# A change to a kernel

A Trainium2 kernel in Tile for eight cores. Each change is traced through the code before it is run; then its result is given, and at the end why.

## The inputs

From the reference program:

~~~python
kernel_name = 'mk_prb_d1_jaxref_r4_c99b77'
~~~

The reference program's inputs, by name, type and shape, before any split over the cores:

~~~text
L0_attn_hidden_states: bfloat16 [4, 2048, 256]
L0_attn_Wq: bfloat16 [256, 256]
L0_attn_bq: bfloat16 [256]
L0_attn_Wk: bfloat16 [256, 256]
L0_attn_bk: bfloat16 [256]
L0_attn_Wv: bfloat16 [256, 256]
L0_attn_bv: bfloat16 [256]
L0_attn_Wo: bfloat16 [256, 256]
L0_attn_bo: bfloat16 [256]
L0_ffn_wg: bfloat16 [256, 16]
L0_ffn_bg: bfloat16 [16]
L0_ffn_w1: bfloat16 [16, 256, 64]
L0_ffn_b1: bfloat16 [16, 64]
L0_ffn_w2: bfloat16 [16, 64, 256]
L0_ffn_b2: bfloat16 [16, 256]
L0_ffn_gamma: bfloat16 [256]
L0_ffn_beta: bfloat16 [256]
~~~

## The kernel

This version passes the check below.

~~~python
import numpy as np
import ml_dtypes
import concourse.bass as bass
from concourse import mybir
BF = mybir.dt.bfloat16
F32 = mybir.dt.float32
F32R = mybir.dt.float32r
I32 = mybir.dt.int32
A = mybir.ActivationFunctionType
OP = mybir.AluOpType
AX = mybir.AxisListType
ET = mybir.EngineType
ALPHA = 3.6
L_LO, L_HI = 1e-30, 1e30
QBS = [(0, 512, range(4)), (512, 256, range(4)), (768, 256, (0, 1)), (768, 128, (2, 3)), (896, 128, (2, 3))]
WIDTH = 1536
def input_shard_spec():
    return {"L0_attn_hidden_states": (("core_a", "core_b"), None, None)}
def _table():
    r = np.arange(128)
    ident = np.eye(128)
    blk = (r[:, None] // 32 == r[None, :] // 32)
    cmask = (r[None, :] == 32 * (r[:, None] // 32) + 16)
    g16 = (r[:, None] % 16 == r[None, :] % 16)
    tri = r[:, None] < r[None, :]
    col16 = (r % 32 == 16)[:, None]
    return np.concatenate([ident, blk, cmask, col16, g16, tri], axis=1).astype(ml_dtypes.bfloat16)
def kernel(tc, ins, outs):
    from contextlib import ExitStack
    with ExitStack() as st:
        st.enter_context(tc.manual_schedule(engines={ET.PE, ET.Activation, ET.DVE, ET.Pool}))
        _body(tc, ins, outs, st)
def _body(tc, ins, outs, st):
    from contextlib import ExitStack
    nc = tc.nc
    names = ["hidden_states", "Wq", "bq", "Wk", "bk", "Wv", "bv", "Wo", "bo"]
    x, Wq, bq, Wk, bk, Wv, bv, Wo, bo = [ins["L0_attn_" + n] for n in names]
    wg, bg, w1, b1, w2, b2, gamma, beta = [
        ins["L0_ffn_" + n] for n in ["wg", "bg", "w1", "b1", "w2", "b2", "gamma", "beta"]]
    out = outs[0]
    GROUPS = [list(range(8))]
    V, S, G, P, Y = nc.vector, nc.scalar, nc.gpsimd, nc.tensor, nc.sync
    tab = nc.inline_tensor(_table(), name="const_tab")
    halves = nc.inline_tensor(np.repeat(np.arange(8) % 2, 128).reshape(8, 128, 1).astype(np.float32), name="half_tab")
    cp = st.enter_context(tc.tile_pool(name="const", bufs=1))
    pm = st.enter_context(tc.psum_pool(name="pm", bufs=1, reuse_waits="tile"))
    qtmp = st.enter_context(tc.tile_pool(name="qtmp", bufs=2, reuse_waits="tile"))
    ph = st.enter_context(tc.tile_pool(name="phase", bufs=1, reuse_waits="tile"))
    pre = ExitStack()
    wp = pre.enter_context(tc.tile_pool(name="wp", bufs=1))
    cols = [0]
    def mm(o, l, r, start, stop, **k):
        cols[0] += r.free_size() * r.partition_size() // 128
        P.matmul(o, lhsT=l, rhs=r, start=start, stop=stop, **k)
    def tr(o, i, idn):
        cols[0] += 128
        P.transpose(o, i, idn)
    pid = nc.sync.partition_id()
    half = nc.sync.snap(pid % 2)
    other = nc.sync.snap(1 - half)
    x_sb = cp.tile([128, 2, 8, 256], BF, name="x_sb")
    xs = x_sb[:].rearrange("p o t d -> p (o t) d")
    xv = x.rearrange("b (h p t) d -> (b h) p t d", h=2, p=128)
    def xload(o, t0):
        hv = half if o == 0 else other
        Y.dma_start(out=x_sb[:, o, t0:t0 + 4], in_=xv[bass.ds(hv, 1)][:, :, t0:t0 + 4, :].rearrange("o p t d -> p (o t) d"))
    consts = cp.tile([128, 641], BF, name="consts")
    wn = {nm: (cp if nm == "o" else wp).tile([128, 2, 256], BF, name="wn_" + nm) for nm in "kqvo"}
    def wload(nm, w, eng):
        eng.dma_start(out=wn[nm][:], in_=w.rearrange("(c p) d -> p c d", p=128))
    w1_bf = wp.tile([128, 2, 16, 64], BF, name="w1_bf")
    S.dma_start(out=consts[:, 0:385], in_=tab[:, 0:385])
    xload(0, 0)
    wload("k", Wk, S)
    wload("q", Wq, S)
    xload(0, 4)
    rows = wp.tile([1, 512], BF, name="rows")
    Y.dma_start(out=rows[:, 0:256], in_=bq.rearrange("(o n) -> o n", o=1))
    wload("v", Wv, Y)
    b1_row = wp.tile([1, 1024], BF, name="b1_row")
    for c in range(2):
        Y.dma_start(out=w1_bf[:, c], in_=w1[:, c * 128:(c + 1) * 128, :].rearrange("e p f -> p e f"))
    xload(1, 0)
    xload(1, 4)
    Y.dma_start(out=b1_row[:], in_=b1.rearrange("(o e) f -> o (e f)", o=1))
    wload("o", Wo, Y)
    Y.dma_start(out=consts[:, 385:641], in_=tab[:, 385:641])
    h_sb = cp.tile([128, 1], F32, name="h_sb")
    Y.dma_start(out=h_sb[:], in_=halves[bass.ds(pid, 1)].rearrange("o p k -> p (o k)"))
    wg_sb = cp.tile([128, 2, 16], BF, name="wg_sb")
    Y.dma_start(out=wg_sb[:], in_=wg.rearrange("(c p) e -> p c e", p=128))
    bv_row = cp.tile([1, 256], BF, name="bv_row")
    Y.dma_start(out=bv_row[:], in_=bv.rearrange("(o n) -> o n", o=1))
    def bcast(ap1d, n, name):
        t = cp.tile([128, n], BF, name=name)
        Y.dma_start(out=t[:], in_=ap1d[:].partition_broadcast(128))
        return t
    bg_b = bcast(bg, 16, "bg_b")
    w2_sb = cp.tile([128, 8, 256], BF, name="w2_sb")
    Y.dma_start(out=w2_sb[:], in_=w2.rearrange("(c two) f d -> (two f) c d", two=2))
    b2_sb = cp.tile([16, 256], BF, name="b2_sb")
    Y.dma_start(out=b2_sb[:], in_=b2[:, :])
    bo_b = bcast(bo, 256, "bo_b")
    ga_b = bcast(gamma, 256, "ga_b")
    be_b = bcast(beta, 256, "be_b")
    ident, blk, cmask = consts[:, 0:128], consts[:, 128:256], consts[:, 256:384]
    g16, tri = consts[:, 385:513], consts[:, 513:641]
    WkT = cp.tile([128, 2, 4, 4, 32], F32R, name="WkT", tag="WkT")
    WqT = cp.tile([128, 2, 4, 4, 32], F32R, name="WqT", tag="WqT")
    WvT = cp.tile([128, 2, 256], F32R, name="WvT")
    WoT = cp.tile([128, 2, 256], BF, name="WoT")
    xn = cp.tile([128, 8, 256], F32R, name="xn")
    xnT = cp.tile([128, 2, 2048], F32R, name="xnT", tag="big")
    v_aug = cp.tile([128, 16, 16, 32], BF, name="v_aug")
    k_aug = [cp.tile([128, 2048], F32R, name=f"k_aug{g}") for g in range(4)]
    q_aug = [cp.tile([128, 1024], F32R, name=f"q_aug{g}") for g in range(4)]
    hT = cp.tile([128, 8, 1024], BF, name="hT")
    kap = cp.tile([128, 4], F32, name="kap")
    bd = cp.tile([128, 4, 128], BF, name="bd")
    cb = cp.tile([128, 4], F32, name="cb")
    bq_pad = cp.tile([128, 4], F32, name="bq_pad")
    b1_sb = cp.tile([128, 8], F32, name="b1_sb")
    col16 = cp.tile([128, 1], F32, name="col16")
    identr = cp.tile([128, 128], F32R, name="identr")
    identf = cp.tile([128, 128], F32, name="identf")
    st6 = cp.tile([128, 16, 6], F32, name="st6")
    mv = cp.tile([128, 16, 2], F32, name="mv")
    rstd = cp.tile([128, 16], F32, name="rstd")
    nmr = cp.tile([128, 16], F32, name="nmr")
    eps = cp.tile([128, 1], F32, name="eps")
    mhalf = cp.tile([128, 4], F32, name="mhalf")
    okall = cp.tile([128, 8, 16], F32, name="okall")
    V.memset(okall[:], 1.0)
    okl = cp.tile([128, 5], F32, name="okl")
    lcp = cp.tile([128, 8, 16], F32, name="lcp")
    w1_sb = wp.tile([128, 2, 1024], F32R, name="w1_sb")
    sq = wp.tile([128, 2, 2, 512], BF, name="sq")
    onec = wp.tile([128, 1], BF, name="onec")
    def misc(dt=F32, n=512):
        return pm.tile([128, n], dt, name="mi", tag="mi")
    def bank2():
        return pm.tile([128, 512], F32, name="av", tag="av")
    def kproj_mm(g, tch, ps):
        for c in range(2):
            mm(ps, WkT[:, c, g].rearrange("p h i -> p (h i)"), xnT[:, c, tch * 512:(tch + 1) * 512], c == 0, c == 1)
    def kproj_ev(g, tch, ps):
        V.tensor_scalar(k_aug[g][:, tch * 512:(tch + 1) * 512], ps, col16[:, 0:1], None, OP.add)
    def qproj_a(g, qh, ps):
        for c in range(2):
            mm(ps, WqT[:, c, g].rearrange("p h i -> p (h i)"), xnT[:, c, qh * 512:(qh + 1) * 512], c == 0, c == 1)
        qs = qproj_ev(g, ps)
        return qs, square(qs, G)
    def qproj_ev(g, ps):
        qs = qtmp.tile([128, 512], F32, name="qs")
        V.tensor_scalar(qs[:], ps, bq_pad[:, g:g + 1], 0.25, OP.add, OP.mult)
        return qs
    def square(qs, eng):
        q2 = qtmp.tile([128, 512], BF, name="q2")
        eng.tensor_tensor(q2[:], qs[:], qs[:], OP.mult)
        return q2
    def qproj_b(g, qh, qs, q2, cps):
        mm(cps, bd[:, g, :], q2[:], True, True)
        V.scalar_tensor_tensor(q_aug[g][:, qh * 512:(qh + 1) * 512], cps, cb[:, g:g + 1], qs[:], OP.add, OP.add)
    with tc.psum_pool(name="pp", bufs=3, reuse_waits="tile") as pp:
        def duo(dt=F32):
            return pp.tile([128, 1024 if dt != BF else 2048], dt, name="duo", tag="duo")
        V.memset(eps[:], 1e-5)
        warm = wp.tile([128, 1], F32, name="warm")
        S.activation(warm[:], eps[:], A.Sqrt)
        zero = wp.tile([128, 512], BF, name="zero")
        V.memset(zero[:], 0.0)
        V.memset(WkT[:].bitcast(F32), 0.0)
        V.memset(WqT[:].bitcast(F32), 0.0)
        V.memset(onec[:], 1.0)
        V.memset(mhalf[:], -0.5)
        phalf = wp.tile([128, 4], F32, name="phalf")
        V.memset(phalf[:], 0.5)
        bqp = wp.tile([1, 4, 4, 32], BF, name="bqp")
        V.memset(bqp[:], 0.0)
        G.memset(v_aug[:, 0:2, :, 16:32], 1.0)
        G.memset(sq[:], 0.0)
        V.tensor_copy(identr[:], ident)
        V.tensor_copy(col16[:], consts[:, 384:385])
        def warmup(n, ps=None):
            ps = ps or misc()
            for _ in range(n):
                mm(ps[:, 0:512], zero[:, 0:128], zero[:], True, True)
        def aggr(t):
            V.bn_aggr(mv[:, t, :], st6[:, t, :])
        def stats(t0, n):
            for t in range(t0, t0 + n):
                V.bn_stats(st6[:, t, :], xs[:, t, :])
                if t > t0:
                    aggr(t - 1)
            aggr(t0 + n - 1)
        def root_own(t0):
            S.activation(rstd[:, t0:t0 + 4], mv[:, t0:t0 + 4, 1], A.Sqrt, bias=eps[:, 0:1])
        def rn_other(t0):
            r4 = rstd[:, t0:t0 + 4]
            G.tensor_scalar(r4, mv[:, t0:t0 + 4, 1], 1e-5, None, OP.add)
            G.tensor_tensor(r4, r4, mhalf[:], OP.pow)
        def norm(eng, dst, t):
            if eng is S:
                S.activation(dst, xs[:, t, :], A.Identity, bias=nmr[:, t:t + 1], scale=rstd[:, t:t + 1])
            else:
                eng.tensor_scalar(dst, xs[:, t, :], mv[:, t, 0:1], rstd[:, t:t + 1], OP.subtract, OP.mult)
        def transp(t0, order):
            tps = [misc()[:].bitcast(F32R), bank2()[:].bitcast(F32R)]
            for j in order:
                for c in range(2):
                    tr(tps[c][:, j * 128:(j + 1) * 128], xn[:, t0 + j, c * 128:(c + 1) * 128], identr[:])
            return [(xnT[:, c, t0 * 128:t0 * 128 + 512], tps[c]) for c in range(2)]
        def wtrans(nm):
            ps = duo(BF)
            for dc in range(2):
                for fc in range(2):
                    tr(ps[:, dc * 256 + fc * 128:dc * 256 + (fc + 1) * 128], wn[nm][:, fc, dc * 128:(dc + 1) * 128], ident)
            src = ps[:, 0:512].rearrange("p (c f) -> p c f", c=2)
            if nm == "v":
                return WvT[:], src
            dst = (WkT if nm == "k" else WqT)[:].rearrange("p c g h i -> p c (g h) i")[:, :, :, 0:16]
            S.copy(dst, src.rearrange("p c (h i) -> p c h i", i=16))
        def expert_mm(ps, c8, qh):
            for c in range(2):
                mm(ps[:, qh * 512:(qh + 1) * 512], w1_sb[:, c, c8 * 128:(c8 + 1) * 128],
                   xnT[:, c, qh * 512:(qh + 1) * 512], c == 0, c == 1)
        def gelu(ps, c8):
            S.activation(hT[:, c8, :], ps[:], A.Gelu, bias=b1_sb[:, c8:c8 + 1])
        def expert_in(c8):
            ps = duo()
            for qh in range(2):
                expert_mm(ps, c8, qh)
            gelu(ps, c8)
        warmup(4)
        wtrans("k")
        wtrans("q")
        warmup(3)
        wv_copy = wtrans("v")
        for i, w in enumerate((WkT, WqT)):
            wv_ = w[:].rearrange("p c g h i -> p c (g h) i")[:, :, :, 0:16]
            G.tensor_tensor(sq[:, i].rearrange("p c (h i) -> p c h i", i=32)[:, :, :, 0:16], wv_, wv_, OP.mult)
        stats(0, 4)
        root_own(0)
        V.bn_stats(st6[:, 4, :], xs[:, 4, :])
        V.tensor_copy(bqp[:, :, :, 0:16], rows[:, 0:256].rearrange("o (g h i) -> o g h i", g=4, h=4))
        V.reciprocal(rstd[:, 0:4], rstd[:, 0:4])
        aggr(4)
        V.scalar_tensor_tensor(nmr[:, 0:4], mv[:, 0:4, 0], -1.0, rstd[:, 0:4], OP.mult, OP.mult)
        for c in range(2):
            G.tensor_copy(w1_sb[:, c], w1_bf[:, c].rearrange("p e f -> p (e f)"))
        norm(S, xn[:, 0], 0)
        norm(V, xn[:, 2], 2)
        norm(V, xn[:, 3], 3)
        norm(S, xn[:, 1], 1)
        S.copy(*wv_copy)
        warmup(3)
        kps = duo()
        for i in range(2):
            for g in range(4):
                for c in range(2):
                    mm(kps[:, i * 4 + g:i * 4 + g + 1], sq[:, i, c, g * 128:(g + 1) * 128], onec[:], c == 0, c == 1)
        for g in range(4):
            mm(kps[:, 16 + g:17 + g], bqp[:, g].rearrange("o h i -> o (h i)"), onec[0:1, :], True, True)
        warmup(3)
        halves_ = transp(0, (0, 2, 3, 1))
        stats(5, 3)
        root_own(4)
        for half_ in halves_:
            S.copy(*half_)
        S.activation(warm[:], eps[:], A.Gelu)
        t1 = wp.tile([128, 4], F32, name="t1")
        t2 = wp.tile([128, 4], BF, name="t2")
        V.tensor_copy(kap[:], kps[:, 0:4])
        V.tensor_copy(bq_pad[:], kps[:, 16:20])
        V.tensor_tensor(t1[:], bq_pad[:], bq_pad[:], OP.mult)
        V.reciprocal(rstd[:, 4:8], rstd[:, 4:8])
        norm(V, xn[:, 4], 4)
        norm(G, xn[:, 7], 7)
        V.tensor_tensor(t1[:], t1[:], kps[:, 4:8], OP.add)
        for t in range(5, 7):
            norm(V, xn[:, t], t)
        V.scalar_tensor_tensor(nmr[:, 4:8], mv[:, 4:8, 0], -1.0, rstd[:, 4:8], OP.mult, OP.mult)
        V.scalar_tensor_tensor(t2[:], t1[:], 0.0625, kap[:], OP.mult, OP.mult)
        vm, qk = duo(), duo()
        mps = vm[:, 512:1024]
        warmup(2, vm)
        qps = qk[:, 0:512]
        for c in range(2):
            mm(qps, WqT[:, c, 0].rearrange("p h i -> p (h i)"), xnT[:, c, 0:512], c == 0, c == 1)
        halves_ = transp(4, (0, 1, 3, 2))
        mm(mps[:, 0:4], blk, t2[:], True, True)
        for c8 in range(8):
            mm(mps[:, 8 + c8:9 + c8], b1_row[:, c8 * 128:(c8 + 1) * 128], onec[0:1, :], True, True)
        e0 = duo()
        expert_mm(e0, 0, 0)
        S.copy(*halves_[0])
        V.tensor_copy(*halves_[1])
        expert_mm(e0, 0, 1)
        V.tensor_copy(b1_sb[:], mps[:, 8:16])
        mu = wp.tile([128, 4], F32, name="mu")
        V.tensor_scalar(mu[:], mps[:, 0:4], 1e-12, None, OP.max)
        G.tensor_tensor(mu[:], mu[:], phalf[:], OP.pow)
        gelu(e0, 0)
        expert_in(1)
        qs = qproj_ev(0, qps)
        q2 = square(qs, V)
        expert_in(2)
        rmu = wp.tile([128, 4], F32, name="rmu")
        V.reciprocal(rmu[:], mu[:])
        V.tensor_scalar(cb[:], mu[:], col16[:, 0:1], -0.5 * ALPHA, OP.mult, OP.mult)
        V.scalar_tensor_tensor(rmu[:], rmu[:], -0.5 * ALPHA, kap[:], OP.mult, OP.mult)
        for g in range(4):
            V.tensor_scalar(bd[:, g, :], cmask, rmu[:, g:g + 1], None, OP.mult)
        xo = ph.tile([128, 8, 256], F32R, name="xo", tag="base")
        stats(8, 4)
        rn_other(8)
        for c8 in range(3, 8):
            expert_in(c8)
        ps = misc()
        qproj_b(0, 0, qs, q2, ps[:])
        ps = duo()[:, 0:512]
        kproj_mm(0, 0, ps)
        kproj_ev(0, 0, ps)
        for t0, vps in ((0, bank2()), (2, misc())):
            for j in range(2):
                for c in range(2):
                    mm(vps[:, j * 256:(j + 1) * 256], xnT[:, c, (t0 + j) * 128:(t0 + j + 1) * 128], WvT[:, c, :], c == 0, c == 1)
            V.tensor_copy(v_aug[:, t0:t0 + 2, :, 0:16], vps[:].rearrange("p (t h i) -> p t h i", t=2, i=16))
        stats(12, 4)
        rn_other(12)
        for t in range(2, 16, 2):
            G.memset(v_aug[:, t:t + 2, :, 16:32], 1.0)
        for t in range(12, 16):
            norm(G, xo[:, t - 8], t)
        G.tensor_copy(identf[:], ident)
        G.tensor_tensor(nmr[:, 8:16], mv[:, 8:16, 0], rstd[:, 8:16], OP.mult)
        G.tensor_scalar(nmr[:, 8:16], nmr[:, 8:16], -1.0, None, OP.mult)
    pre.close()
    pS = st.enter_context(tc.psum_pool(name="pS", bufs=2, reuse_waits="tile"))
    prb = st.enter_context(tc.tile_pool(name="prb", bufs=4, reuse_waits="tile"))
    osb = st.enter_context(tc.tile_pool(name="osb", bufs=2, reuse_waits="tile"))
    lp = st.enter_context(tc.tile_pool(name="late", bufs=1, reuse_waits="tile"))
    base = ph.tile([128, 8, 256], F32, name="base", tag="base")
    send = lp.tile([128, 8 * 256 + 16], BF, name="send")
    onq = lp.tile([128, 8, 256], BF, name="onq")
    G.memset(onq[:], 0.0)
    maskT = ph.tile([16, 1024], BF, name="maskT")
    def pack(qbs):
        banks = []
        for bi, (q0, w, gs) in enumerate(qbs):
            r = 512 // w
            for g in gs:
                for k0 in range(0, 16, r):
                    for h in range(4):
                        banks.append([(bi, g, k0 + j, h, j * w, w, q0) for j in range(r)])
        chunks = []
        for i in range(0, len(banks), WIDTH // 512):
            part_ = banks[i:i + WIDTH // 512]
            ch = [(u[:4] + (512 * n + u[4],) + u[5:], u[4]) for n, b_ in enumerate(part_) for u in b_]
            ch.sort(key=lambda e: (e[0][0], e[0][1], e[1]))
            chunks.append(([e[0] for e in ch], 512 * len(part_)))
        return chunks
    def normalise(q0, w, g, o):
        nt, t0 = w // 128, q0 // 128
        ps = misc(F32R)
        for t in range(nt):
            tr(ps[:, t * 128:(t + 1) * 128], o[:, t * 128:(t + 1) * 128], identr[:])
        pv = ps[:, 0:w].rearrange("p (t h i) -> p t h i", t=nt, h=4).bitcast(F32)
        lv = lcp[:, t0:t0 + nt, 4 * g:4 * g + 4]
        rl = osb.tile([128, 4, 4], F32, name="rl")
        V.tensor_scalar(lv, pv[:, :, :, 16], 1e-35, None, OP.max)
        V.reciprocal(rl[:, 0:nt], lv)
        dst = onq[:, t0:t0 + nt, g * 64:(g + 1) * 64].rearrange("p t (h i) -> p t h i", h=4)
        V.tensor_tensor(dst, pv[:, :, :, 0:16], rl[:, 0:nt].unsqueeze(3).to_broadcast([128, nt, 4, 16]), OP.mult)
        if q0 + w < 1024 or g < 3:
            within(okall[:, t0:t0 + nt, 4 * g:4 * g + 4], lv)
    def within(ok, lv):
        V.tensor_scalar(ok, lv, L_HI, None, OP.is_le)
        V.scalar_tensor_tensor(ok, lv, L_LO, ok, OP.is_ge, OP.mult)
    def attention(qbs, lanes, done):
        chunks = pack(qbs)
        av, left = {}, {}
        hist = []
        urgent, held, heavy = [], [], [False]
        quads = {}
        def collect(ch, p):
            for (bi, g, kt, h, c, w, q0) in ch[0]:
                quads.setdefault((bi, g, kt), []).append((h, p, c, w))
        def avs(i, drain=False):
            summed = 0
            for key in sorted(k for k in quads if len(quads[k]) == 4):
                bi, g, kt = key
                if (bi, g) not in av:
                    av[bi, g] = pm.tile([128, 512], F32, name="av", tag="av")
                    left[bi, g] = 16
                first, last = left[bi, g] == 16, left[bi, g] == 1
                for h, p, c, w in sorted(quads.pop(key), key=lambda e: e[0]):
                    mm(av[bi, g][32 * h:32 * h + 32, 0:w], v_aug[:, kt, 4 * g + h, :], p[:, c:c + w],
                       first, last, tile_position=(0, 32 * h))
                left[bi, g] -= 1
                summed += 1
                if last:
                    o = osb.tile([128, 512], F32R, name="o")
                    V.tensor_copy(o[:, 0:w], av[bi, g][:, 0:w])
                    urgent.append((i, bi, g, o))
                    if not drain:
                        state["quads"] = summed
                        return True
            state["quads"] = summed
        def step(i):
            if held:
                if next(held[0]) != "hold":
                    held.pop()
                return
            if urgent and urgent[0][0] < i:
                _, bi, g, o = urgent.pop(0)
                q0, w, _ = qbs[bi]
                normalise(q0, w, g, o)
                done(bi, g)
                return
            if i <= 20 or not (lanes[1] or lanes[0]):
                order = (0, 1)
            elif i % 2 and lanes[0]:
                order = (0, 1)
            elif state["heavy"]:
                order = () if i % 4 else (1,)
            else:
                order = (1, 0)
            for ln in order:
                while lanes[ln]:
                    try:
                        if next(lanes[ln][0]) == "hold":
                            held.append(lanes[ln][0])
                        return
                    except StopIteration:
                        lanes[ln].pop(0)
        spare = 0
        for i, ch in enumerate(chunks):
            s = pS.tile([128, WIDTH], F32, name="s")
            for n in (min(spare, 512), spare - 512):
                if n > 0:
                    mm(s[:, 0:n], w2_sb[:, 0, 0:128], w2_sb[:, 0:2].rearrange("p c d -> p (c d)")[:, 0:n], True, True)
            for (bi, g, kt, h, c, w, q0) in ch[0]:
                mm(s[:, c:c + w], k_aug[g][32 * h:32 * h + 32, kt * 128:(kt + 1) * 128],
                   q_aug[g][32 * h:32 * h + 32, q0:q0 + w], True, True, tile_position=(32 * h, 0))
            p = prb.tile([128, WIDTH], BF, name="p")
            S.activation(p[:, :ch[1]], s[:, :ch[1]], A.Exp)
            hist.append((ch, p))
            if len(hist) > 2:
                collect(*hist.pop(0))
            waits = avs(i)
            if i == 0:
                continue
            if i == 1:
                ps = bank2()
                for _ in range(4):
                    mm(ps[:], w2_sb[:, 0, 0:128], w2_sb[:, 0:2].rearrange("p c d -> p (c d)"), True, True)
            c0 = cols[0]
            step(i)
            heavy[0] = cols[0] - c0 >= 800
            spare = max(0, ((1024 if waits else 768) if i < 150 else 704) - cols[0] + c0)
        while hist:
            collect(*hist.pop(0))
        avs(len(chunks), True)
        while urgent or any(lanes):
            step(len(chunks) + 1)
    def fill_v(t0):
        ps = misc()
        for j in range(2):
            for c in range(2):
                mm(ps[:, j * 256:(j + 1) * 256], xnT[:, c, (t0 + j) * 128:(t0 + j + 1) * 128], WvT[:, c, :], c == 0, c == 1)
        V.tensor_copy(v_aug[:, t0:t0 + 2, :, 0:16], ps[:].rearrange("p (t h i) -> p t h i", t=2, i=16))
    def fill_k(tch):
        ps = misc()
        kproj_mm(0, tch, ps[:])
        kproj_ev(0, tch, ps[:])
    def fill_x(t0, c):
        ps = misc(F32R)
        for j in range(4):
            tr(ps[:, j * 128:(j + 1) * 128], xo[:, t0 - 8 + j, c * 128:(c + 1) * 128], identr[:])
        V.tensor_copy(xnT[:, c, t0 * 128:t0 * 128 + 512], ps[:])
    def rest():
        def idle():
            pass
        query = prep_q(1, 0)
        norms = {(fill_k, 1): (8, 9), (fill_v, 4): (10, 11)}
        for f, *a in [(fill_k, 1), (fill_v, 4), (fill_x, 8, 0), (fill_x, 8, 1), (idle,), (fill_v, 6), (fill_k, 2),
                      (fill_x, 12, 0), (fill_x, 12, 1), (fill_v, 8), (idle,), (fill_k, 3), (fill_v, 10), (next, query),
                      (fill_v, 12), (prep_k1,), (next, query), (fill_v, 14), (idle,)]:
            f(*a)
            for t in norms.get((f, *a), ()):
                norm(V, xo[:, t - 8], t)
            yield
    def prep_k1():
        next(state["keys 1"])
    def prep_k(g):
        for tch in range(4):
            ps = misc()
            kproj_mm(g, tch, ps[:])
            kproj_ev(g, tch, ps[:])
            yield
    def prep_q(g, qh):
        ps = misc()
        qs, q2 = qproj_a(g, qh, ps[:])
        yield
        ps = misc()
        qproj_b(g, qh, qs, q2, ps[:])
        yield
    state = {"heavy": True}
    def gate():
        xT = ph.tile([128, 2, 2048], BF, name="xT", tag="base")
        for hf in range(2):
            for c in range(2):
                ps = misc(BF, 1024)
                for j in range(8):
                    tr(ps[:, j * 128:(j + 1) * 128], xs[:, hf * 8 + j, c * 128:(c + 1) * 128], ident)
                V.tensor_copy(xT[:, c, hf * 1024:(hf + 1) * 1024], ps[:])
                yield
        state["heavy"] = False
        lg = lp.tile([128, 16, 16], F32, name="lg")
        ps = misc()
        for t in range(16):
            for c in range(2):
                mm(ps[:, t * 16:(t + 1) * 16], xT[:, c, t * 128:(t + 1) * 128], wg_sb[:, c, :], c == 0, c == 1)
        ones = lp.tile([128, 128], BF, name="ones")
        V.memset(ones[:], 1.0)
        cs = lp.tile([128, 16], F32, name="cs")
        b3 = lambda a: a.unsqueeze(2).to_broadcast([128, 16, 16])
        e3 = lambda a: a.unsqueeze(1).to_broadcast([128, 16, 16])
        V.tensor_tensor(lg[:], ps[:, 0:256].rearrange("p (t e) -> p t e", e=16), b3(rstd[:]), OP.mult)
        yield
        ps = misc()
        for c in range(2):
            mm(ps[:, 0:16], ones[:], wg_sb[:, c, :], c == 0, c == 1)
        V.tensor_copy(cs[:], ps[:, 0:16])
        ex = lp.tile([128, 16, 16], F32, name="ex")
        V.tensor_tensor(ex[:], b3(nmr[:]), e3(cs[:]), OP.mult)
        yield
        V.tensor_tensor(lg[:], lg[:], ex[:], OP.add)
        V.tensor_tensor(lg[:], lg[:], e3(bg_b[:]), OP.add)
        m1 = lp.tile([128, 16], F32, name="m1")
        V.tensor_reduce(m1[:], lg[:], AX.X, OP.max)
        V.tensor_tensor(lg[:], lg[:], b3(m1[:]), OP.subtract)
        yield
        S.activation(ex[:], lg[:], A.Exp)
        yield
        V.tensor_reduce(m1[:], ex[:], AX.X, OP.add)
        V.reciprocal(m1[:], m1[:])
        V.tensor_tensor(ex[:], ex[:], b3(m1[:]), OP.mult)
        yield
        V.tensor_reduce(m1[:], ex[:], AX.X, OP.max)
        V.tensor_tensor(lg[:], ex[:], b3(m1[:]), OP.is_ge)
        yield
        V.scalar_tensor_tensor(lg[:], lg[:], -4.0, ex[:], OP.mult, OP.add)
        V.tensor_reduce(m1[:], lg[:], AX.X, OP.max)
        yield
        V.tensor_scalar(m1[:], m1[:], 0.0, None, OP.max)
        V.tensor_tensor(lg[:], ex[:], b3(m1[:]), OP.is_ge)
        V.tensor_tensor(ex[:], ex[:], lg[:], OP.mult)
        yield
        allm = cp.tile([128, 8, 128], F32, name="allm")
        mine = lp.tile([128, 128], F32, name="mine")
        V.tensor_copy(mine[:], ex[:, 0:8, :].rearrange("p t e -> p (t e)"))
        with tc.collective(replica_groups=GROUPS, shared_outs=[allm[:]], sems=1) as cc:
            inc = cc.remote_dma_broadcast_einops(allm[:], mine[:], remote_sem=cc.sems[0], repeat="R p f -> S p R f")
            cc.wait_inc(cc.sems[0], inc, acquire=[allm[:]])
        state["ex"], state["allm"] = ex, allm
        yield
    def denominators():
        allm, ex = state["allm"], state["ex"]
        dn = lp.tile([128, 2, 128], F32, name="dn")
        for par in range(2):
            V.tensor_tensor(dn[:, par], allm[:, par], allm[:, par + 2], OP.add)
            V.tensor_tensor(dn[:, par], dn[:, par], allm[:, par + 4], OP.add)
            V.tensor_tensor(dn[:, par], dn[:, par], allm[:, par + 6], OP.add)
            yield
        V.tensor_scalar(dn[:], dn[:], 1e-6, None, OP.add)
        V.reciprocal(dn[:, 0], dn[:, 0])
        yield
        V.reciprocal(dn[:, 1], dn[:, 1])
        h1 = lp.tile([128, 1], F32, name="h1")
        V.tensor_scalar(h1[:], h_sb[:], -1.0, 1.0, OP.mult, OP.add)
        yield
        rd = lp.tile([128, 2, 128], F32, name="rd")
        V.tensor_scalar(rd[:, 0], dn[:, 0], h1[:, 0:1], None, OP.mult)
        V.scalar_tensor_tensor(rd[:, 0], dn[:, 1], h_sb[:, 0:1], rd[:, 0], OP.mult, OP.add)
        V.tensor_scalar(rd[:, 1], dn[:, 1], h1[:, 0:1], None, OP.mult)
        V.scalar_tensor_tensor(rd[:, 1], dn[:, 0], h_sb[:, 0:1], rd[:, 1], OP.mult, OP.add)
        exf = ex[:].rearrange("p (o t) e -> p o (t e)", o=2)
        V.scalar_tensor_tensor(rd[:], exf, 4.0, rd[:], OP.mult, OP.mult)
        state["rd"] = rd
        yield
    def select():
        rd = state["rd"]
        RT = lp.tile([128, 256], F32, name="RT")
        ps = misc()
        for o in range(2):
            tr(ps[:, o * 128:(o + 1) * 128], rd[:, o], identf[:])
        V.tensor_copy(RT[:], ps[:, 0:256])
        cand = lp.tile([128, 1], I32, name="cand")
        V.memset(cand[:], 1 << 30)
        cnt = lp.tile([128, 1], BF, name="cnt")
        kb = lp.tile([128, 1], I32, name="kb")
        junk = lp.tile([128, 256], BF, name="junk")
        for bit in range(30, -1, -1):
            V.tensor_scalar(junk[:], RT[:], cand[:].bitcast(F32)[:, 0:1], None, OP.is_ge, OP.add, accum_out=cnt[:])
            yield
            ps = misc()
            mm(ps[:, 0:1], g16, cnt[:], True, True)
            V.tensor_scalar(kb[:], ps[:, 0:1], 1023.5, float(1 << bit), OP.is_lt, OP.mult)
            V.scalar_tensor_tensor(cand[:], cand[:], (1 << bit) >> 1, kb[:], OP.bitwise_or, OP.bitwise_xor)
        T = cand
        Tf = T[:].bitcast(F32)[:, 0:1]
        gtT = lp.tile([128, 256], BF, name="gtT")
        eqT = lp.tile([128, 256], BF, name="eqT")
        cg = lp.tile([128, 1], F32, name="cg")
        ce = lp.tile([128, 1], F32, name="ce")
        V.tensor_scalar(gtT[:], RT[:], Tf, None, OP.is_gt, OP.add, accum_out=cg[:])
        V.tensor_scalar(eqT[:], RT[:], Tf, None, OP.is_equal)
        V.tensor_reduce(ce[:], eqT[:, 128:256], AX.X, OP.add)
        V.tensor_tensor(ce[:], ce[:], h_sb[:], OP.mult)
        yield
        bc = lp.tile([128, 2, 128], BF, name="bc")
        V.tensor_copy(bc[:, 0], cg[:].to_broadcast([128, 128]))
        V.tensor_copy(bc[:, 1], ce[:].to_broadcast([128, 128]))
        ge = lp.tile([128, 2, 8, 16], BF, name="ge")
        ps = misc(BF, 1024)
        tr(ps[:, 0:128], gtT[:, 0:128], ident)
        tr(ps[:, 128:256], eqT[:, 0:128], ident)
        V.tensor_copy(ge[:].rearrange("p a t e -> p (a t e)"), ps[:, 0:256])
        yield
        ps = misc()
        mm(ps[:, 0:16], bc[:, 0], g16[:, 0:16], True, False)
        mm(ps[:, 0:16], bc[:, 1], g16[:, 0:16], False, False)
        for t in range(8):
            mm(ps[:, 0:16], tri, ge[:, 1, t], False, t == 7)
        lim = lp.tile([128, 16], F32, name="lim")
        V.tensor_scalar(lim[:], ps[:, 0:16], -1.0, 1024.0, OP.mult, OP.add)
        cum = lp.tile([128, 8, 16], F32, name="cum")
        V.memset(cum[:, 0], 0.0)
        for t in range(7):
            V.tensor_tensor(cum[:, t + 1], cum[:, t], ge[:, 1, t], OP.add)
            if t == 3:
                yield
        yield
        V.tensor_tensor(cum[:], cum[:], lim[:].unsqueeze(1).to_broadcast([128, 8, 16]), OP.is_lt)
        V.tensor_tensor(cum[:], cum[:], ge[:, 1], OP.mult)
        mk = lp.tile([128, 8, 16], BF, name="mk")
        V.tensor_tensor(mk[:], cum[:], ge[:, 0], OP.add)
        yield
        ps = misc(BF, 1024)
        for t in range(8):
            tr(ps[0:16, t * 128:(t + 1) * 128], mk[:, t, :], ident)
        V.tensor_copy(maskT[:], ps[0:16, :])
        md = nc.dram_tensor("mask_rows", [16, 1024], BF)
        Y.dma_start(out=md[:, :], in_=maskT[:])
        mb = cp.tile([128, 8, 1024], BF, name="mb", tag="big")
        for two in range(2):
            src = md[:, :].rearrange("(c two) t -> two c t", two=2)[two]
            Y.dma_start(out=mb[two * 64:(two + 1) * 64], in_=src.partition_broadcast(64))
        state["mb"] = mb
        for _ in range(6):
            yield
    one1 = lp.tile([1, 1], BF, name="one1")
    G.memset(one1[:], 1.0)
    bo2 = lp.tile([128, 256], F32, name="bo2")
    def ffn():
        ps = misc(BF, 1024)
        for dc in range(2):
            for fc in range(2):
                tr(ps[:, dc * 256 + fc * 128:dc * 256 + (fc + 1) * 128], wn["o"][:, fc, dc * 128:(dc + 1) * 128], ident)
        V.tensor_copy(WoT[:], ps[:, 0:512].rearrange("p (c f) -> p c f", c=2))
        yield
        bvr = lp.tile([128, 2, 128], BF, name="bvr")
        ps = misc()
        for c in range(2):
            mm(ps[:, c:c + 1], bv_row[:, c * 128:(c + 1) * 128], one1[:], True, True)
        for c in range(2):
            V.tensor_copy(bvr[:, c], ps[:, c:c + 1].to_broadcast([128, 128]))
        yield
        ps = misc()
        for c in range(2):
            mm(ps[:, 0:256], bvr[:, c], WoT[:, c, :], c == 0, c == 1)
        V.tensor_tensor(bo2[:], ps[:, 0:256], bo_b[:], OP.add)
        V.tensor_tensor(bo2[:], bo2[:], be_b[:], OP.add)
        xr = [cp.tile([128, 4, 256], F32, name=f"xr{w}", tag=w) for w in ("WkT", "WqT")]
        for t in range(8):
            G.tensor_tensor(xr[t // 4][:, t % 4], xs[:, t, :], bo2[:], OP.add)
        yield
        mb = state["mb"]
        mv2 = lp.tile([128, 8, 2], F32, name="mv2")
        def mask(t):
            h = hT[:, :, t * 128:(t + 1) * 128]
            V.tensor_tensor(h, h, mb[:, :, t * 128:(t + 1) * 128], OP.mult)
        mask(0)
        yield
        for t in range(8):
            if state["quads"] < 2:
                yield
            ps = misc()
            for c8 in range(8):
                if c8 == 4:
                    if t < 7:
                        mask(t + 1)
                    yield "hold"
                mm(ps[:, 0:256], hT[:, c8, t * 128:(t + 1) * 128], w2_sb[:, c8, :], c8 == 0, False)
            mm(ps[:, 0:256], maskT[:, t * 128:(t + 1) * 128], b2_sb[:], False, True)
            V.tensor_tensor(base[:, t], ps[:, 0:256], xn[:, t, :], OP.add)
            s6 = osb.tile([128, 6], F32, name="s6")
            V.bn_stats(s6[:], base[:, t])
            V.bn_aggr(mv2[:, t], s6[:])
            yield
        ve = lp.tile([128, 8], F32, name="ve")
        V.tensor_scalar(ve[:], mv2[:, :, 1], 1e-5, None, OP.add)
        yi = lp.tile([128, 8], I32, name="yi")
        V.tensor_scalar(yi[:], ve[:].bitcast(I32), 1, None, OP.logical_shift_right)
        V.tensor_scalar(yi[:], yi[:], -1.0, float(0x5f3759df), OP.mult, OP.add)
        y = yi[:].bitcast(F32)
        tt = lp.tile([128, 8], F32, name="tt")
        yield
        for n in range(4):
            V.tensor_tensor(tt[:], y, y, OP.mult)
            V.tensor_tensor(tt[:], tt[:], ve[:], OP.mult)
            V.tensor_scalar(tt[:], tt[:], -0.5, 1.5, OP.mult, OP.add)
            V.tensor_tensor(y, y, tt[:], OP.mult)
            if n % 2:
                yield
        state["ln"] = mv2, y, xr
        yield
    def finish_base(t):
        mv2, y, xr = state["ln"]
        V.scalar_tensor_tensor(base[:, t], base[:, t], mv2[:, t, 0:1], ga_b[:], OP.subtract, OP.mult)
        V.scalar_tensor_tensor(base[:, t], base[:, t], y[:, t:t + 1], xr[t // 4][:, t % 4], OP.mult, OP.add)
    def project(t, src_add, dst, chunks, first=True):
        ps = misc(BF, 1024)
        onT = osb.tile([128, 256], BF, name="onT")
        lo, n = chunks[0][0], len(chunks)
        for c, _, _ in chunks:
            tr(ps[:, c * 128:(c + 1) * 128], onq[:, t, c * 128:(c + 1) * 128], ident)
        V.tensor_copy(onT[:, lo * 128:(lo + n) * 128], ps[:, lo * 128:(lo + n) * 128])
        if first:
            finish_base(t)
        yield
        ps = misc()
        for i, (c, r0, r1) in enumerate(chunks):
            mm(ps[:, 0:256], onT[r0:r1, c * 128:(c + 1) * 128], WoT[r0:r1, c, :], i == 0, i == n - 1)
        V.tensor_tensor(dst, ps[:, 0:256], src_add, OP.add)
        yield
    ov = out.rearrange("b (h p t) d -> p (b h) t d", h=2, p=128)
    ALL = [(0, 0, 128), (1, 0, 128)]
    FIRST3 = [(0, 0, 128), (1, 0, 64)]
    def exchange(t0, nt, every):
        n = nt * 256
        with tc.collective(replica_groups=GROUPS, shared_outs=[every], sems=1) as cc:
            inc = cc.remote_dma_broadcast_einops(every, send[:, t0 * 256:t0 * 256 + n], remote_sem=cc.sems[0], repeat="R p f -> S p R f")
            cc.wait_inc(cc.sems[0], inc, acquire=[every])
        if nt == 1:
            Y.dma_start(out=ov[:, :, t0, :], in_=every)
            return
        for r in range(8):
            Y.dma_start(out=ov[:, r, t0:t0 + nt, :], in_=every[:, r].rearrange("p (t d) -> p t d", d=256))
    def block_out(bi):
        q0, w, _ = QBS[bi]
        t0, nt = q0 // 128, w // 128
        for t in range(t0, t0 + nt):
            yield from project(t, base[:, t], send[:, t * 256:(t + 1) * 256], ALL)
        if bi == 0:
            every = cp.tile([128, 8, nt * 256], BF, name="every0", tag="big")[:]
        elif bi == 3:
            every = state["ev"][0]
        else:
            ev2 = cp.tile([128, 2, 8 * 512], BF, name="ev2", tag="big")
            state["ev"] = [ev2[:, 1, o:o + 2048].rearrange("p (r d) -> p r d", r=8) for o in (0, 2048)]
            every = ev2[:, 0].rearrange("p (r f) -> p r f", r=8)
        exchange(t0, nt, every)
        yield
    okone = lp.tile([128, 1], BF, name="okone")
    G.memset(okone[:], 1.0)
    not16 = lp.tile([128, 1], F32, name="not16")
    G.tensor_scalar(not16[:], col16[:], -1.0, 1.0, OP.mult, OP.add)
    part = lp.tile([128, 256], F32, name="part")
    def partial_out():
        V.tensor_reduce(okl[:, 4:5], okall[:].rearrange("p t h -> p (t h)"), AX.X, OP.min)
        yield from project(7, base[:, 7], part[:], FIRST3)
    okm = lp.tile([128, 1], F32, name="okm")
    def blend(a, b, at):
        for n, _ in enumerate(b):
            yield
            if n in at:
                next(a)
                yield
    def queries(qh, gs):
        a, b = [prep_q(g, qh) for g in gs]
        for it in (a, b, a, b):
            next(it)
            yield
    state["keys 1"] = prep_k(1)
    lead = [rest(), state["keys 1"]] + [blend(prep_q(g, 0), prep_k(g), (0, 2)) for g in (2, 3)] + [queries(1, (0, 1)), queries(1, (2, 3))]
    lanes = [lead, [gate(), denominators(), select(), ffn()]]
    def done(bi, g):
        if g == 3 and bi in (0, 1, 3):
            lanes[1].append(block_out(bi))
        if g == 2 and bi == 4:
            lanes[0].append(partial_out())
    attention(QBS, lanes, done)
    ps = pS.tile([128, WIDTH * 2], BF, name="s", tag="s")
    onT = osb.tile([128, 256], BF, name="onT")
    tr(ps[:, 0:128], onq[:, 7, 128:256], ident)
    within(okl[:, 0:4], lcp[:, 7, 12:16])
    V.tensor_copy(onT[:, 0:128], ps[:, 0:128])
    V.tensor_reduce(okm[:], okl[:], AX.X, OP.min)
    ps = pS.tile([128, WIDTH], F32, name="s", tag="s")
    mm(ps[:, 0:256], onT[64:128, 0:128], WoT[64:128, 1, :], True, True)
    V.tensor_tensor(send[:, 7 * 256:8 * 256], ps[:, 0:256], part[:], OP.add)
    oks = lp.tile([128, 8], F32, name="oks")
    every = state["ev"][1]
    HALF = [slice(0, 64), slice(64, 128)]
    with tc.collective(replica_groups=GROUPS, shared_outs=[every, oks[:]], sems=3) as cc:
        ok_inc = cc.remote_dma_broadcast_einops(oks[:].unsqueeze(2), okm[:], remote_sem=cc.sems[2], repeat="R p f -> S p R f")
        incs = [cc.remote_dma_broadcast_einops(every[hp], send[hp, 7 * 256:8 * 256], remote_sem=cc.sems[n], repeat="R p f -> S p R f")
                for n, hp in enumerate(HALF)]
        cc.wait_inc(cc.sems[2], ok_inc, acquire=[oks[:]])
        for n, hp in enumerate(HALF):
            cc.wait_inc(cc.sems[n], incs[n], acquire=[every[hp]])
    for hp in HALF:
        Y.dma_start(out=ov[hp, :, 7, :], in_=every[hp])
    okp = lp.tile([128, 1], BF, name="okp")
    V.tensor_reduce(okm[:], oks[:], AX.X, OP.min)
    V.tensor_copy(okp[:], okm[:])
    ps = misc()
    mm(ps[0:1, 0:1], okp[:], okone[:], True, True)
    bad = lp.tile([1, 1], I32, name="bad")
    V.tensor_scalar(bad[:], ps[0:1, 0:1], 127.5, None, OP.is_lt)
    flag = nc.values_load(bad[0:1, 0:1], min_val=0, max_val=1)
    with tc.If(flag > 0):
        for g in range(4):
            V.tensor_scalar(q_aug[g][:], q_aug[g][:], not16[:, 0:1], None, OP.mult)
        for g in range(4):
            for t in range(8):
                mx = osb.tile([128, 2, 4], F32, name="mx")
                for h in range(4):
                    for kh in range(2):
                        sp = pS.tile([128, WIDTH], F32, name="s", tag="s")
                        for k in range(2):
                            mm(sp[:, k * 512:(k + 1) * 512], q_aug[g][32 * h:32 * h + 32, t * 128:(t + 1) * 128],
                               k_aug[g][32 * h:32 * h + 32, kh * 1024 + k * 512:kh * 1024 + (k + 1) * 512], True, True,
                               tile_position=(32 * h, 0))
                        V.tensor_reduce(mx[:, kh, h:h + 1], sp[:, 0:1024], AX.X, OP.max)
                mneg = osb.tile([128, 4, 32], F32, name="mneg")
                V.memset(mneg[:], 0.0)
                V.tensor_tensor(mx[:, 0], mx[:, 0], mx[:, 1], OP.max)
                V.tensor_scalar(mneg[:, :, 16], mx[:, 0], -1.0, None, OP.mult)
                ps = misc()
                tr(ps[:, 0:128], mneg[:].rearrange("p h i -> p (h i)"), identf[:])
                qt = q_aug[g][:, t * 128:(t + 1) * 128]
                V.tensor_tensor(qt, qt, ps[:, 0:128], OP.add)
        attention(QBS, [[], []], lambda bi, g: None)
        for t in range(8):
            for _ in project(t, base[:, t], send[:, t * 256:(t + 1) * 256], ALL, False):
                pass
        for t in range(0, 8, 4):
            exchange(t, 4, cp.tile([128, 8, 1024], BF, name=f"again{t}", tag="big")[:])
~~~

## The check

Each version is built for the chip and then run in the instruction-level simulator with its race detector on. The run must end, and the outputs must be finite and agree with the reference within bounds. A version can fail by a data race, a semaphore race, a deadlock, NaN or inf, wrong values, a read of memory that it has not written, or a refusal by the build. The simulator fills memory that was never written with NaN and refuses most reads of bytes that still belong to an earlier tile. Tile gives a tile its slot at its first write; tiles of one tag take their slots in the order in which the code first writes them, while other ready work may be reordered; a deadlock over slots is found when the kernel is built.

## Change 1, to the kernel above

~~~diff
--- before.py
+++ after.py
@@ -182,7 +182,7 @@
         V.tensor_copy(identr[:], ident)
         V.tensor_copy(col16[:], consts[:, 384:385])
         def warmup(n, ps=None):
-            ps = ps or misc()
+            ps = misc() if ps is None else ps
             for _ in range(n):
                 mm(ps[:, 0:512], zero[:, 0:128], zero[:], True, True)
         def aggr(t):
@@ -326,15 +326,9 @@
                 for c in range(2):
                     mm(vps[:, j * 256:(j + 1) * 256], xnT[:, c, (t0 + j) * 128:(t0 + j + 1) * 128], WvT[:, c, :], c == 0, c == 1)
             V.tensor_copy(v_aug[:, t0:t0 + 2, :, 0:16], vps[:].rearrange("p (t h i) -> p t h i", t=2, i=16))
-        stats(12, 4)
-        rn_other(12)
         for t in range(2, 16, 2):
             G.memset(v_aug[:, t:t + 2, :, 16:32], 1.0)
-        for t in range(12, 16):
-            norm(G, xo[:, t - 8], t)
         G.tensor_copy(identf[:], ident)
-        G.tensor_tensor(nmr[:, 8:16], mv[:, 8:16, 0], rstd[:, 8:16], OP.mult)
-        G.tensor_scalar(nmr[:, 8:16], nmr[:, 8:16], -1.0, None, OP.mult)
     pre.close()
     pS = st.enter_context(tc.psum_pool(name="pS", bufs=2, reuse_waits="tile"))
     prb = st.enter_context(tc.tile_pool(name="prb", bufs=4, reuse_waits="tile"))
@@ -449,12 +443,13 @@
             if len(hist) > 2:
                 collect(*hist.pop(0))
             waits = avs(i)
-            if i == 0:
+            if i == 0 and lanes[0]:
+                fill_v(4, bank2())
                 continue
-            if i == 1:
-                ps = bank2()
-                for _ in range(4):
-                    mm(ps[:], w2_sb[:, 0, 0:128], w2_sb[:, 0:2].rearrange("p c d -> p (c d)"), True, True)
+            if i == 1 and lanes[0]:
+                step(i)
+                fill_v(6, bank2())
+                continue
             c0 = cols[0]
             step(i)
             heavy[0] = cols[0] - c0 >= 800
@@ -464,8 +459,8 @@
         avs(len(chunks), True)
         while urgent or any(lanes):
             step(len(chunks) + 1)
-    def fill_v(t0):
-        ps = misc()
+    def fill_v(t0, ps=None):
+        ps = misc() if ps is None else ps
         for j in range(2):
             for c in range(2):
                 mm(ps[:, j * 256:(j + 1) * 256], xnT[:, c, (t0 + j) * 128:(t0 + j + 1) * 128], WvT[:, c, :], c == 0, c == 1)
@@ -483,13 +478,20 @@
         def idle():
             pass
         query = prep_q(1, 0)
-        norms = {(fill_k, 1): (8, 9), (fill_v, 4): (10, 11)}
-        for f, *a in [(fill_k, 1), (fill_v, 4), (fill_x, 8, 0), (fill_x, 8, 1), (idle,), (fill_v, 6), (fill_k, 2),
-                      (fill_x, 12, 0), (fill_x, 12, 1), (fill_v, 8), (idle,), (fill_k, 3), (fill_v, 10), (next, query),
-                      (fill_v, 12), (prep_k1,), (next, query), (fill_v, 14), (idle,)]:
+        def late():
+            for t in range(8, 12):
+                norm(V, xo[:, t - 8], t)
+        def last():
+            stats(12, 4)
+            rn_other(12)
+            for t in range(12, 16):
+                norm(G, xo[:, t - 8], t)
+            G.tensor_tensor(nmr[:, 8:16], mv[:, 8:16, 0], rstd[:, 8:16], OP.mult)
+            G.tensor_scalar(nmr[:, 8:16], nmr[:, 8:16], -1.0, None, OP.mult)
+        for f, *a in [(fill_k, 1), (late,), (last,), (fill_x, 8, 0), (fill_x, 8, 1), (idle,), (fill_k, 2), (idle,), (fill_v, 8),
+                      (fill_x, 12, 0), (fill_x, 12, 1), (fill_k, 3), (fill_v, 10), (idle,), (next, query), (fill_v, 12),
+                      (prep_k1,), (next, query), (fill_v, 14), (idle,)]:
             f(*a)
-            for t in norms.get((f, *a), ()):
-                norm(V, xo[:, t - 8], t)
             yield
     def prep_k1():
         next(state["keys 1"])
~~~

### Trace

1. The hunks in order.
   - `warmup`: `ps or misc()` becomes an `is None` test (tag `mi`).
   - Setup tail: `stats(12, 4)`, `rn_other(12)`, the G norms into `xo[:, 4:8]` and the two `nmr[:, 8:16]` ops are removed.
   - `attention`: trip 0 runs `fill_v(4, bank2())`. Trip 1 runs `step(i)` then `fill_v(6, bank2())`, both only with `lanes[0]` non-empty. The dummy matmuls go (tag `av`, one PSUM bank).
   - `fill_v` gains an optional `ps`.
   - `rest`: `late` (V norms of tiles 8 to 11) and `last` (the removed block) become items; the list grows from 19 to 20.

2. `warmup`. `warmup(4)` passes None and takes `misc()`; `warmup(2, vm)` keeps `vm`, a 1024-column F32 tile, and writes `ps[:, 0:512]`. Same bytes as intended. Closed.

3. Do the moved lines still find their operands after `pre.close()`? `stats` uses `st6`, `mv` and `xs`. `rn_other` uses `rstd`, `mv`, `mhalf`. The norms use `xs`, `mv`, `rstd`. All are `cp` tiles; `mhalf` is `cp.tile([128, 4]...)` and was set by `V.memset(mhalf[:], -0.5)`. Only `phalf`, `zero`, `onec` and the like live in `wp`, and no moved line names them. The functions are defined in `_body`, so the closure reaches them. G operands are all SBUF, which respects the Trainium skill's PSUM page: GpSimd has no PSUM access.

4. Are the removed results read before the new place writes them? `rstd[:, 12:16]`, `mv[:, 12:16]` and `nmr[:, 8:16]` are read later only by `last` itself and by `gate` (`b3(rstd[:])`, `b3(nmr[:])`). `late` reads `mv[8:12]` and `rstd[8:12]`, still written by `stats(8, 4)` and `rn_other(8)` in setup. In the first 20 trips `order = (0, 1)`, and lane 0 yields one item per trip, so item n runs at trip n: `late` at 2, `last` at 3. `gate` cannot begin before trip 21. The writers precede the readers on every path.

5. `xnT` and `xo`. `fill_x(8, 0)` and `(8, 1)` are at trips 4 and 5, after `late`. `fill_x(12, *)` are at 10 and 11, after `last` wrote `xo[:, 4:8]`. `fill_k(2)` (columns 1024 to 1535) is at 7; `fill_v(8)` at 9, `fill_k(3)` at 12, `fill_v(10)` at 13, `fill_v(12)` at 16, `fill_v(14)` at 19. Each reads `xnT` columns already filled. `fill_v(4)` and `fill_v(6)` read columns 512 to 1023, filled by setup's `transp(4, ...)`.

6. Do keys arrive before the scores? Block 0 has one unit per bank and three banks per chunk, so chunk i holds banks 3i to 3i+2, with kt = bank // 4. Kt 4 starts at bank 16, chunk 5; kt 8 at bank 32, chunk 10; kt 12 at bank 48, chunk 16. `fill_k` runs at trips 1, 7, 12. Each is before its chunk.

7. Do values arrive before the sums? `collect` hands over chunk i-2 at trip i, before `step(i)`. Kt completes with bank 4kt+3.
   - Kt 4: bank 19, chunk 6, trip 8; filled at trip 0.
   - Kt 6: bank 27, chunk 9, trip 11; filled at 1.
   - Kt 8: bank 35, chunk 11, trip 13; filled at 9.
   - Kt 10: bank 43, chunk 14, trip 16; filled at 13.
   - Kt 12: bank 51, chunk 17, trip 19; filled at 16.
   - Kt 14: bank 59, chunk 19, trip 21; filled at 19.
   The upper halves, 16:32, come from the G memsets that remain in setup. No gap.

8. Group 1 starts at bank 64, chunk 21. `prep_k1` is item 17 and the two `next(query)` items are 15 and 18, so keys 0 to 511 and `q_aug[1][:, 0:512]` are ready by trip 18. At trip 21 `rest` stops and the same call advances `state["keys 1"]`: tch 1. Trip 22 has `order = ()`. Trip 23 gives tch 2; trip 24 normalises (0, 0); trip 25 gives tch 3. The needs are bank 80 (chunk 26), bank 96 (chunk 32), bank 112 (chunk 37). Met, with the one-item shift included.

9. Group 2: `blend` yields k0, qa, k1, k2, qb, k3 at trips 27, 29, 31, 33, 35, 37; bank 128 lies in chunk 42. Group 3: 39, 41, 43, then 45 goes to an urgent normalise, 47, 49, 51; bank 192 is in chunk 64. The second-half queries run at 53 to 67; block 1 begins at bank 256, chunk 85. In time.

10. Could the delay let `partial_out` read `state["ln"]` before `ffn` sets it? Lane 1 holds about 88 steps after the four heavy ones: roughly 12 on even trips to 64, then nearly every trip from 68, with some seven normalises between, ending near 151. The (4, 2) sum ends at about bank 496 of 512, chunk 165, so `done` comes near trip 168. A shift of a trip or two leaves room.

11. Tag `base`: `base = ph.tile(...)` is now called before the first write of `xo`. Does that reorder the slot? A slot goes at the first write: `xo` at trip 2, `xT` at trip 28 when `gate` starts, `base` in `ffn`. Last `xo` read is trip 11. The order of writes stays `xo`, `xT`, `base`; no reader of an earlier tile follows the next tile's write.

12. Tag `av`, one buffer. Setup's `vps` is copied out; trip 0's tile is written by 4 matmuls and copied by V; trip 1's likewise. The first accumulator is created in `avs` at trip 2 or later, since `hist` must exceed 2. No accumulator is open when either `bank2()` is written. In `fill_v` each 256-column half is a complete start/stop pair before the next half starts, so the bank-wide clearing of written bits that the Trainium skill's PSUM page gives for the first matmul harms no open sum.

13. Could engine queues form a cycle? PE's `fill_x(12)` waits on G norms, which wait on V's `stats(12, 4)`; V's earlier entries in these trips are copies of `fill_v(4)`, `fill_k(1)` and `fill_v(6)`, whose matmuls precede on PE, and the norms of `late`, whose `rn_other(8)` precedes on G. Every wait points to earlier code.

14. The fallback call uses `[[], []]`: both conditions are false, so trip 0 runs `step(0)` with nothing queued, and `spare` becomes 768. Trip 1 writes dummy columns of its own `s`, then the scores overwrite them with start set. On the main path `spare` stays 0 until trip 2, and `heavy[0]` is never read. Legal.

15. Forecast: the riskiest new access is `fill_v(6, bank2())` sharing the single `av` bank; it closes on `if len(hist) > 2`, which keeps the first accumulator after it. The late `xo` writes close on the item order. No fault found; the version should pass.

Verdict before the run: it passes the check (chance of passing: 92 in 100).

### Result

The version passed the check.

## Why change 1 passed

A near version deadlocked:

~~~text
concourse.bass_interp.DeadlockException: Deadlock detected!
Tile mb_2388 (needed by I-2389, InstDMACopy from kernel.py::662) is waiting for a slot of tag 'big' of pool 'const' (bufs=1); all of that tag's slots are held by xnT_159.
If the tiles on a line above must be live at the same time, raise bufs= for their tag or give some of them another tag.
Core 0, ins I-2572, InstTensorTensor from kernel.py::696 deadlocked waiting for instruction I-2389, InstDMACopy from kernel.py::662 to complete in instruction I-2572
Core 0, ins I-2572, InstTensorTensor from kernel.py::696 deadlocked waiting for instruction I-2390, InstDMACopy from kernel.py::662 to complete in instruction I-2572
[cut]
~~~

From that version to this one:

~~~diff
--- before.py
+++ after.py
@@ -183,5 +183,5 @@
         V.tensor_copy(col16[:], consts[:, 384:385])
         def warmup(n, ps=None):
-            ps = ps or misc()
+            ps = misc() if ps is None else ps
             for _ in range(n):
                 mm(ps[:, 0:512], zero[:, 0:128], zero[:], True, True)
@@ -444,8 +444,8 @@
                 collect(*hist.pop(0))
             waits = avs(i)
-            if i == 0:
+            if i == 0 and lanes[0]:
                 fill_v(4, bank2())
                 continue
-            if i == 1:
+            if i == 1 and lanes[0]:
                 step(i)
                 fill_v(6, bank2())
@@ -461,5 +461,5 @@
             step(len(chunks) + 1)
     def fill_v(t0, ps=None):
-        ps = ps or misc()
+        ps = misc() if ps is None else ps
         for j in range(2):
             for c in range(2):
~~~

The place most easily broken is the second call, `attention(QBS, [[], []], lambda bi, g: None)`, inside `tc.If(flag > 0)`. `fill_v` reads `xnT`. That tile holds the only slot of tag `big` in pool `const` (`bufs=1`), and `mb`, `every0`, `ev2` and the `again` tiles follow it in that tag. `mb` can be written only once every `xnT` reader is done.

On the main path, trips 0 and 1 read `xnT` long before `select` loads `mb`, and `lanes[0]` is then `lead`, not empty. In the fallback it is `[]`, so `if i == 0 and lanes[0]:` and `if i == 1 and lanes[0]:` keep `fill_v` out.

The near version tested only `i == 0` and `i == 1`, so the fallback also emitted `fill_v(4, bank2())` and `fill_v(6, bank2())`. The two `is None` lines of the diff only choose a PSUM tile; they add or remove no reader of `xnT`. `xnT` then had readers behind code that needs `mb`, so its release waited on them, and they on `mb`. The message names the slot and its holder: `mb_2388` waits for a slot of `big`, all held by `xnT_159`. The part shown does not name the late readers; they come from the code. I-2572 waiting on the two copies is likely the `mask` multiply.

In the branches that the change replaces, the kernel before it read only `w2_sb` at trip 1 and nothing at trip 0. The deciding rule, one slot freed after its last reader, comes from the code and the message. The fallback's values are not shown to have been run.

On a chip. No chip run of this version is shown, and a pass in the simulator leaves that open.

The trace in hindsight. Step 14 decided it: with `[[], []]` "both conditions are false", so the fallback never calls `fill_v`. It did not say why that matters: `xnT` shares tag `big` with `mb`, and steps 11 and 12 followed slots only for `base` and `av`. Step 15 therefore ranked `fill_v(6, bank2())` on the `av` bank as the riskiest access, while the near version fails on `big`. The pass settles the slot doubts of steps 11 and 12 and the queue doubt of step 13. The margin in step 10, a count given as "about 88" steps ending "near 151", is an estimate, though the pass fits it.

To carry over. When work is moved into a function that is also called on a fallback path, list the tiles it newly reads there and check that no later tile of the same single-slot tag is needed before that second call.
